# A change to a kernel

A Trainium2 kernel in Tile for eight cores. Each change is traced through the code before it is run; then its result is given, and at the end why.

## The inputs

From the reference program:

~~~python
kernel_name = 'mk_rec_standalone_d1_rec_r8_2bf238'
_drawn_inputs = setup_float32
def setup_float32(seed: int=0):
    np.random.seed(seed)
    _w = jnp.asarray
    def _rec_inputs():
        import jax
        import jax.numpy as jnp
        _rk = jax.random.key(0)
        r_behavior_emb = -0.000161372 + 0.999968 * jax.random.normal(jax.random.fold_in(_rk, 1), (512, 200, 128), jnp.float32)
        r_candidate_emb = 0.00222621 + 0.99962 * jax.random.normal(jax.random.fold_in(_rk, 2), (512, 128), jnp.float32)
        return (r_behavior_emb, r_candidate_emb)
    r_behavior_emb, r_candidate_emb = _rec_inputs()
    def _L0_rec_setup():
        import jax, jax.numpy as jnp
        import numpy as np
        B, S, E = (512, 200, 128)
        ATT_H, MLP_H = (128, 256)
        def _glorot(key, shape):
            fan_in, fan_out = (shape[0], shape[1])
            lim = np.sqrt(6.0 / (fan_in + fan_out)).astype(np.float32)
            return jax.random.uniform(key, shape, jnp.float32, -lim, lim)
        key = jax.random.key(0)
        ks = jax.random.split(key, 10)
        return {'behavior_emb': jax.random.normal(ks[0], (B, S, E), jnp.float32), 'candidate_emb': jax.random.normal(ks[1], (B, E), jnp.float32), 'fc1_w': _glorot(ks[2], (2 * E, ATT_H)), 'fc1_b': jnp.zeros((ATT_H,), jnp.float32), 'fc2_w': _glorot(ks[3], (ATT_H, 1)), 'fc2_b': jnp.zeros((1,), jnp.float32), 'mlp1_w': _glorot(ks[4], (2 * E, MLP_H)), 'mlp1_b': jnp.zeros((MLP_H,), jnp.float32), 'mlp2_w': _glorot(ks[5], (MLP_H, 1)), 'mlp2_b': jnp.zeros((1,), jnp.float32)}
    _L0_rec_all = _L0_rec_setup()
    _L0_rec_in = {k: v for k, v in _L0_rec_all.items() if k in ('fc1_w', 'fc1_b', 'fc2_w', 'fc2_b', 'mlp1_w', 'mlp1_b', 'mlp2_w', 'mlp2_b')}
    del _L0_rec_all
    return {'r_behavior_emb': r_behavior_emb, 'r_candidate_emb': r_candidate_emb, 'L0_rec_fc1_w': _L0_rec_in['fc1_w'], 'L0_rec_fc1_b': _L0_rec_in['fc1_b'], 'L0_rec_fc2_w': _L0_rec_in['fc2_w'], 'L0_rec_fc2_b': _L0_rec_in['fc2_b'], 'L0_rec_mlp1_w': _L0_rec_in['mlp1_w'], 'L0_rec_mlp1_b': _L0_rec_in['mlp1_b'], 'L0_rec_mlp2_w': _L0_rec_in['mlp2_w'], 'L0_rec_mlp2_b': _L0_rec_in['mlp2_b']}
def setup_float32(seed=0):
    import zlib
    import numpy as np
    out = dict(_drawn_inputs(seed))
    spreads = {'L0_rec_fc1_b': (0.0, 0.8), 'L0_rec_mlp1_b': (0.0, 0.1)}
    factors = {}
    for name, (base, spread) in spreads.items():
        noise = np.random.default_rng([zlib.crc32(name.encode()), seed]).standard_normal(out[name].shape)
        drawn = base * np.exp(spread * noise) if base else spread * noise
        out[name] = jnp.asarray(drawn.astype(out[name].dtype))
    for name, factor in factors.items():
        out[name] = (out[name] * factor).astype(out[name].dtype)
    return out
def setup_inputs():
    return {k: jnp.asarray(v).astype(jnp.bfloat16) for k, v in setup_float32(0).items()}
~~~

## The kernel

This version passes the check below.

~~~python
from contextlib import ExitStack
from concourse import mybir
F32 = mybir.dt.float32
BF16 = mybir.dt.bfloat16
ALU = mybir.AluOpType
ACTF = mybir.ActivationFunctionType
AX = mybir.AxisListType
ET = mybir.EngineType
NG = 4
NC_ = 25
NCP = 26
SPLITS = [[5, 6, 3, 5, 6], [8, 6, 6, 5], [7, 6, 7, 5], [6, 6, 4, 4, 4, 1]]
BATCHES = [(0,), (1,), (2,), (3,), (4,), (5,), (6,), (7, 8), (9, 10), (11, 12), (13, 14), (15, 16), (17, 18)]
TBANK = ['ph', 'ph', 'l', 'h', 'l', 'h', 'l', 'two', 'two', 'two', 'two', 'two', 'two']
COPY_SB = (3, 5, 7, 9, 11, 13, 15, 16, 17, 18)
LOADS = [[5, 6, 3, 5, 6], [8, 6, 6, 5], [13, 12], [9, 8, 8]]
TOGETHER = [(0,), (1,), (2,), (3,)]
WPOS = 2
POOL_A = (0, 2)
ORDER = (
    "T0 c0 T1 pcT F0 c1 cc pcc T2 neg T3 H0 c2 negx F1 c3 T4 H1 F2 T5 c4 S0 H2 T6 c5 F3 c6 F4 b3 S1 H4 T7 "
    "S2 F5 c7 H3 F6 b5 T8 H6 S3 c8 S4 F7 H5 F8 b7 T9 H8 s0 S6 c9 F9 H7 F10 m00 b9 m01 T10 H10 S7 c10 F11 "
    "m02 H9 F12 b11 T11 H12 S8 S5 c11 F13 H11 s1 F14 b13 m10 m03 m11 T12 H14 S10 e0 S12 F15 c12 A0 S9 m12 "
    "S11 b15 H13 F16 S14 m20 b16 H15 r0 F17 W0 m21 m13 b17 m22 F18 H16 S13 S15 V0 b18 m23 H17 e1 Z e2 H18 "
    "S16 A1 S17 r1 A2 B2 S18 K m30 R0 W1 m31 V1 m32 m33 r2 W2 e3 R1 V2 r3 A3 B3 C3 W3 R2 X3 Q0 D3 V3 R3 "
    "Q2 x0 Q3 y0 x1 l0 y1 g0 l1 g1 "
)
def input_shard_spec():
    ax = ("core_a", "core_b", "hbm")
    return {"r_behavior_emb": (ax, None, None), "r_candidate_emb": (ax, None)}
def kernel(tc, ins, outs):
    nc = tc.nc
    x = ins["r_behavior_emb"]
    cand = ins["r_candidate_emb"]
    fc1w, fc1b = ins["L0_rec_fc1_w"], ins["L0_rec_fc1_b"]
    fc2w = ins["L0_rec_fc2_w"]
    m1w, m1b = ins["L0_rec_mlp1_w"], ins["L0_rec_mlp1_b"]
    m2w, m2b = ins["L0_rec_mlp2_w"], ins["L0_rec_mlp2_b"]
    out = outs[0]
    xg = x[:, :, :].flatten().rearrange("(g p c e) -> g p c e", g=NG, p=128, c=NC_)
    sbs = []
    for g in range(NG):
        c0 = 0
        for n in SPLITS[g]:
            sbs.append((g, c0, n))
            c0 += n
    NS = len(sbs)
    with (
        tc.sbuf_pool(name="const", bufs=1) as cp,
        tc.sbuf_pool(name="xt", bufs=8) as xtp,
        tc.sbuf_pool(name="hr", bufs=18) as hrp,
        tc.sbuf_pool(name="hb", bufs=8) as hbp,
        tc.sbuf_pool(name="sm", bufs=4) as smp,
        tc.psum_pool(name="ph", bufs=2) as php,
        tc.psum_pool(name="ps", bufs=2) as psp,
        ExitStack() as two_banks,
        tc.manual_schedule(engines={ET.PE, ET.DVE, ET.Activation, ET.SP, ET.Pool}),
    ):
        xs = [cp.tile([128, NC_, 128], BF16, name=f"x{g}") for g in range(NG)]
        cnd = cp.tile([64, 128], BF16, name="cnd")
        wfc1 = cp.tile([128, 2, 128], BF16, name="wfc1")
        b1 = cp.tile([128, 1], BF16, name="b1")
        w2 = cp.tile([128, 1], BF16, name="w2")
        mb = cp.tile([128, 257], BF16, name="mb")
        mw2 = cp.tile([128, 2], BF16, name="mw2")
        wm1 = cp.tile([128, 2, 256], BF16, name="wm1")
        loads = []
        for g in range(NG):
            c0 = 0
            for n in LOADS[g]:
                loads.append((g, c0, n))
                c0 += n
        for i, (g, c0, n) in enumerate(loads):
            if i == WPOS:
                nc.sync.dma_start(out=wfc1[:], in_=fc1w[:, :].rearrange("(t e) h -> e t h", t=2))
            nc.sync.dma_start(out=xs[g][:, c0:c0 + n, :], in_=xg[g, :, c0:c0 + n, :])
        ones = cp.tile([128, 128], BF16, name="ones")
        ident = cp.tile([128, 128], BF16, name="ident")
        maskx = cp.tile([128, 16, NCP], BF16, name="maskx")
        nc.vector.memset(ones[:], 1.0)
        nc.vector.memset(ident[:], 0.0)
        nc.vector.memset(maskx[:], 1.0)
        nc.vector.memset(mb[:], 0.0)
        t1 = [cp.tile([128, 32], F32, name=f"t1_{k}") for k in range(NG)]
        Es = [cp.tile([128, NCP], BF16, name=f"E{k}") for k in range(NG)]
        for k in range(NG):
            nc.vector.memset(t1[k][:], 0.0)
            nc.vector.memset(Es[k][:], 0.0)
        nc.gpsimd.dma_start(out=cnd[:], in_=cand[:, :])
        nc.gpsimd.dma_start(out=b1[:], in_=fc1b[:].rearrange("(p o) -> p o", o=1))
        nc.gpsimd.affine_select(out=ident[:], in_=ident[:], pattern=[[-1, 128]], base=0, channel_multiplier=1,
                                compare_op=ALU.not_equal, fill=1.0)
        nc.gpsimd.dma_start(out=w2[:], in_=fc2w[:, :])
        nc.gpsimd.affine_select(out=maskx[:], in_=maskx[:], pattern=[[-8, 16], [0, NCP]], base=0, channel_multiplier=1,
                                compare_op=ALU.is_ge, fill=0.0)
        nc.gpsimd.affine_select(out=maskx[:], in_=maskx[:], pattern=[[8, 16], [0, NCP]], base=7, channel_multiplier=-1,
                                compare_op=ALU.is_ge, fill=0.0)
        def load_mlp():
            nc.gpsimd.dma_start(out=wm1[:], in_=m1w[:, :].rearrange("(t e) h -> e t h", t=2))
            nc.gpsimd.dma_start(out=mb[0:1, 0:256], in_=m1b[:].rearrange("(o f) -> o f", o=1))
            nc.gpsimd.dma_start(out=mw2[:], in_=m2w[:, :].rearrange("(t p) o -> p (t o)", p=128), allow_slow_non_contiguous=True)
            nc.gpsimd.dma_start(out=mb[0:1, 256:257], in_=m2b[:].rearrange("(p o) -> p o", o=1))
        warm = psp.tile([128, 512], F32, name="S")
        def warm_up(n):
            wmov = ones[:].rearrange("p (o f) -> p o f", o=1).broadcast_to([128, n, 128])
            nc.tensor.matmul(warm[:, :128 * n].rearrange("p (o f) -> p o f", o=n), ones[:], wmov, start=True, stop=True)
        for n in (4, 4, 4, 4, 2):
            warm_up(n)
        candT = cp.tile([128, 64], BF16, name="candT")
        negx = cp.tile([128, 64, 8], BF16, name="negx")
        negc = cp.tile([128, 64], F32, name="negc")
        XT, HR, SP = {}, {}, {}
        TP = {}
        open_pool = []
        def pool2(kind):
            if not open_pool or open_pool[-1][0] != kind:
                two_banks.close()
                open_pool.append((kind, two_banks.enter_context(tc.psum_pool(name=kind, bufs=1))))
            return open_pool[-1][1]
        def st_T(j):
            ks = BATCHES[j]
            chunks = [(sbs[k][0], sbs[k][1] + i) for k in ks for i in range(sbs[k][2])]
            bank = TBANK[j]
            if bank in ("l", "h"):
                pt = pool2("pxt").tile([128, 8, 128], BF16, name="lo" if bank == "l" else "hi")[:]
                for i, (g, c) in enumerate(chunks):
                    nc.tensor.transpose(pt[:, i, :], xs[g][:, c, :], ident[:])
                TP[j] = [pt.rearrange("p c (o r) -> p o c r", o=1)]
                return
            if bank == "lh":
                pt = [pool2("pxt").tile([128, 16, 64], BF16, name=nm)[:] for nm in ("lo", "hi")]
                TP[j] = [t.rearrange("p (o c) r -> p o c r", o=1) for t in pt]
            else:
                both = php.tile([128, 2, 16, 64], BF16, name="ph") if bank == "ph" else pool2("pxt2").tile([128, 2, 16, 64], BF16, name="both")
                pt = [both[:, 0], both[:, 1]]
                TP[j] = [both[:]]
            for i, (g, c) in enumerate(chunks):
                for h in range(2):
                    q = slice(64 * h, 64 * h + 64)
                    nc.tensor.transpose(pt[h][:, i, :], xs[g][q, c, :], ident[q, q])
        def st_c(j):
            ks = BATCHES[j]
            m = sum(sbs[k][2] for k in ks)
            xt = xtp.tile([128, 16, 128], BF16, name="xt")
            w = 128 // len(TP[j])
            for h, pt in enumerate(TP[j]):
                xo = xt[:, :m, w * h:w * h + w].rearrange("p c (o r) -> p o c r", o=pt.shape[1])
                nc.scalar.copy(xo.bitcast(F32), pt[:, :, :m, :].bitcast(F32))
            i = 0
            for k in ks:
                XT[k] = (xt, i)
                i += sbs[k][2]
        PH, HB = {}, {}
        def st_F(k):
            g, c0, n = sbs[k]
            ph = php.tile([128, 8, 128], F32, name="ph")
            for j in range(0, n, 4):
                m = min(4, n - j)
                nc.tensor.matmul(ph[:, j:j + m, :], wfc1[:, 0, :], XT[k][0][:, XT[k][1] + j:XT[k][1] + j + m, :], start=True, stop=True)
            PH[k] = ph
        def st_b(k):
            n = sbs[k][2]
            HB[k] = hbp.tile([128, 8, 128], BF16, name="hb")
            nc.scalar.copy(HB[k][:, :n, :], PH[k][:, :n, :])
        def st_H(k):
            g, c0, n = sbs[k]
            hr = HR[k] = hrp.tile([128, 8, 128], BF16, name="hr")
            if k in COPY_SB:
                nb = negx[:, 16 * g:16 * g + 16, :].rearrange("p (o b) q -> p o (b q)", o=1).broadcast_to([128, n, 128])
                nc.vector.tensor_tensor(hr[:, :n, :], HB[k][:, :n, :], nb, ALU.max)
            else:
                nb = negc[:, 16 * g:16 * g + 16].rearrange("p (o b q) -> p o b q", o=1, q=1).broadcast_to([128, n, 16, 8])
                nc.vector.tensor_tensor(hr[:, :n, :].rearrange("p c (b q) -> p c b q", q=8),
                                        PH[k][:, :n, :].rearrange("p c (b q) -> p c b q", q=8), nb, ALU.max)
        left = [len(s) for s in SPLITS]
        def st_S(k):
            g, c0, n = sbs[k]
            first = g not in SP
            if first:
                SP[g] = psp.tile([128, 512], F32, name="S")
            left[g] -= 1
            for j in range(n):
                nc.tensor.matmul(SP[g][:, c0 + j:c0 + j + 1], HR[k][:, j, :], w2[:], start=first and j == 0,
                                 stop=left[g] == 0 and j == n - 1, skip_group_check=True)
        def st_s(g):
            ssb = smp.tile([128, NC_], F32, name="ssb")
            nc.scalar.copy(ssb[:], SP[g][:, :NC_])
            SP[g] = ssb
        NM, R, MQ, M4, RF, A_ = {}, {}, {}, {}, {}, {}
        def lead(g):
            return next((c[-1], c.index(g)) for c in TOGETHER if g in c)
        def sm_0(g):
            k, i = lead(g)
            nc.vector.tensor_reduce(t1[k][:, i:i + 1], SP[g][:, :NC_], AX.X, ALU.max, negate=True)
        def sm_1(g):
            MQ[g] = smp.tile([128, 32], F32, name="t2")
            nc.vector.transpose(MQ[g][:], t1[g][:])
        def sm_2(g):
            M4[g] = smp.tile([128, 4], F32, name="m4")
            nc.vector.tensor_reduce(M4[g][:], MQ[g][:].rearrange("p (b q) -> p b q", q=8), AX.X, ALU.min)
        def sm_3(g):
            NM[g] = smp.tile([128, 32], F32, name="t4")
            nc.vector.transpose(NM[g][:], M4[g][:].rearrange("p (b q) -> p b q", q=1).broadcast_to([128, 4, 8]))
        def sm_e(g):
            k, i = lead(g)
            R[g] = smp.tile([128, 1], F32, name="r")
            nc.scalar.activation(Es[g][:, :NC_], SP[g][:, :NC_], ACTF.Exp, bias=NM[k][:, i:i + 1], accum_out=R[g][:])
        un = [cp.tile([128, 48], BF16, name="un0"), cp.tile([128, 16], BF16, name="un1")]
        def st_A(g):
            A_[g] = cp.tile([128, 16, NCP], BF16, name=f"A{g}")
            a_part(g, 0, (NCP, NCP, 13, 6)[g])
        def st_B(g):
            a_part(g, 6, 12) if g == NG - 1 else a_part(g, 13, NCP)
        def st_C(g):
            a_part(g, 12, NCP)
        def a_part(g, a, b):
            eng = nc.gpsimd if g in POOL_A else nc.vector
            eb = Es[g][:].rearrange("p (o c) -> p o c", o=1).broadcast_to([128, 16, NCP])
            eng.tensor_tensor(A_[g][:, :, a:b], eb[:, :, a:b], maskx[:, :, a:b], ALU.mult)
        def st_r(g):
            RF[g] = cp.tile([128, 16], BF16, name=f"rf{g}")
            if g in POOL_A:
                nc.gpsimd.tensor_scalar(RF[g][:], maskx[:, :, 0], R[g][:], None, ALU.mult)
            else:
                nc.scalar.activation(RF[g][:], maskx[:, :, 0], ACTF.Copy, scale=R[g][:])
        UB = {}
        def u_of(g):
            if g < 2:
                if "01" not in UB:
                    UB["01"] = pool2("pu").tile([128, 2, 64], F32, name="lo")
                t = UB["01"]
                return t[:, 0, 16 * g:16 * g + 16], t[:, 1, 16 * g:16 * g + 16]
            if g not in UB:
                UB[g] = pool2("pu").tile([128, 16], F32, name="hi")
            if g == 2:
                return UB[g][:, 0, 0:16], UB[g][:, 1, 0:16]
            return UB[g][:], SP[g][:, 32:48]
        def ws_pe(g, a, b):
            for c in range(a, b):
                nc.tensor.matmul(u_of(g)[0], xs[g][:, c, :], A_[g][:, :, c], start=(c == 0), stop=(c == NC_ - 1))
        def st_D(g):
            nc.tensor.matmul(u_of(g)[1], ones[:], RF[g][:], start=True, stop=True, skip_group_check=True)
        def st_W(g):
            ws_pe(g, 0, 13 if g < NG - 1 else 6)
        def st_X(g):
            ws_pe(g, 6, 12)
        def st_V(g):
            ws_pe(g, 13 if g < NG - 1 else 12, NC_)
            if g < NG - 1:
                st_D(g)
        rc = cp.tile([128, 64], F32, name="rc")
        def cols(g):
            return slice(0, 32) if g == 0 else slice(16 * g, 16 * g + 16)
        def st_R(g):
            nc.vector.reciprocal(rc[:, 16 * g:16 * g + 16], u_of(g)[1])
        def st_Q(g):
            nc.vector.tensor_tensor(un[0][:, cols(g)] if g < 3 else un[1][:], UB["01"][:, 0, 0:32] if g == 0 else u_of(g)[0], rc[:, cols(g)], ALU.mult)
        CC = {}
        def cand_op(o):
            if o == "pcT":
                CC["T"] = psp.tile([128, 64], BF16, name="S")
                nc.tensor.transpose(CC["T"][:], cnd[:], ident[:64, :64])
            elif o == "cc":
                nc.vector.tensor_copy(candT[:], CC["T"][:])
            elif o == "pcc":
                CC["c"] = psp.tile([128, 64], F32, name="S")
                nc.tensor.matmul(CC["c"][:], wfc1[:, 1, :], candT[:], start=True, stop=True)
            elif o == "neg":
                nc.vector.tensor_scalar(negc[:], CC["c"][:], b1[:], -1.0, ALU.add, ALU.mult)
            elif o == "negx":
                nc.gpsimd.tensor_copy(negx[:], negc[:].rearrange("p (b q) -> p b q", q=1).broadcast_to([128, 64, 8]))
                load_mlp()
        MLP = {}
        PART = [(0, 48), (48, 64)]
        def st_Z(_):
            pa = php.tile([128, 2, 512], F32, name="ph")
            pb = php.tile([128, 2, 512], F32, name="ph")
            MLP["pz"] = [pa[:, 0, 0:96].rearrange("p (t b) -> p t b", t=2), pb[:, 0, 0:32].rearrange("p (t b) -> p t b", t=2)]
            MLP["pl"] = [pa[0:1, 1, 0:48], pb[0:1, 0, 64:80]]
            UB[2] = pb[:, 1, 0:128].rearrange("p (t b) -> p t b", t=2)
            MLP["z"] = [cp.tile([128, 2, b - a], BF16, name=f"z{a}") for a, b in PART]
            MLP["lg"] = cp.tile([1, 64], BF16, name="lg")
            for i, (a, b) in enumerate(PART):
                one = ones[:, 0:b - a]
                for t in range(2):
                    p = MLP["pz"][i][:, t, :]
                    nc.tensor.matmul(p, wm1[:, 1, 128 * t:128 * t + 128], candT[:, a:b], start=t == 0, stop=False, skip_group_check=True)
                    nc.tensor.matmul(p, mb[:, 128 * t:128 * t + 128], one, start=False, stop=False, skip_group_check=True)
        def st_K(_):
            for i, (a, b) in enumerate(PART):
                nc.tensor.matmul(MLP["pl"][i], mb[:, 256:257], ones[:, 0:b - a], start=i == 0, stop=False, skip_group_check=True)
        def st_x(i):
            a, b = PART[i]
            for t in range(2):
                nc.tensor.matmul(MLP["pz"][i][:, t, :], wm1[:, 0, 128 * t:128 * t + 128], un[i][:], start=False, stop=True, skip_group_check=True)
        def st_y(i):
            nc.scalar.activation(MLP["z"][i][:], MLP["pz"][i], ACTF.Relu)
        def st_l(i):
            for t in range(2):
                nc.tensor.matmul(MLP["pl"][i], mw2[:, t:t + 1], MLP["z"][i][:, t, :], start=False, stop=t == 1, skip_group_check=True)
        def st_g(i):
            a, b = PART[i]
            nc.scalar.copy(MLP["lg"][:, a:b], MLP["pl"][i])
        SM = [sm_0, sm_1, sm_2, sm_3]
        one_op = {"T": st_T, "c": st_c, "F": st_F, "b": st_b, "H": st_H, "S": st_S, "s": st_s, "e": sm_e, "A": st_A, "B": st_B, "C": st_C, "X": st_X, "r": st_r, "D": st_D,
                  "W": st_W, "V": st_V, "R": st_R, "Z": st_Z, "K": st_K, "Q": st_Q,
                  "x": st_x, "y": st_y, "l": st_l, "g": st_g}
        for o in ORDER.split():
            if o in ("pcT", "cc", "pcc", "neg", "negx"):
                cand_op(o)
            elif o[0] == "m":
                SM[int(o[2])](int(o[1]))
            else:
                one_op[o[0]](int(o[1:] or 0))
        lg = MLP["lg"]
        every = cp.tile([1, 8, 64], BF16, name="every")
        with tc.collective(replica_groups=[list(range(8))], shared_outs=[every[:]], sems=1) as cc:
            (recv,) = cc.sems
            inc = cc.remote_dma_broadcast_einops(every[:], lg[:], remote_sem=recv, repeat="R p f -> S p R f")
            cc.wait_inc(recv, inc, acquire=[every[:]])
        nc.sync.dma_start(out=out[:].rearrange("(o f) -> o f", o=1), in_=every[:].rearrange("p r f -> p (r f)"))
~~~

## The check

Each version is built for the chip and then run in the instruction-level simulator with its race detector on. The run must end, and the outputs must be finite and agree with the reference within bounds. A version can fail by a data race, a semaphore race, a deadlock, NaN or inf, wrong values, a read of memory that it has not written, or a refusal by the build. The simulator fills memory that was never written with NaN and refuses most reads of bytes that still belong to an earlier tile. Tile gives a tile its slot at its first write; tiles of one tag take their slots in the order in which the code first writes them, while other ready work may be reordered; a deadlock over slots is found when the kernel is built.

## Change 1, to the kernel above

~~~diff
--- before.py
+++ after.py
@@ -22,8 +22,8 @@
     "S2 F5 c7 H3 F6 b5 T8 H6 S3 c8 S4 F7 H5 F8 b7 T9 H8 s0 S6 c9 F9 H7 F10 m00 b9 m01 T10 H10 S7 c10 F11 "
     "m02 H9 F12 b11 T11 H12 S8 S5 c11 F13 H11 s1 F14 b13 m10 m03 m11 T12 H14 S10 e0 S12 F15 c12 A0 S9 m12 "
     "S11 b15 H13 F16 S14 m20 b16 H15 r0 F17 W0 m21 m13 b17 m22 F18 H16 S13 S15 V0 b18 m23 H17 e1 Z e2 H18 "
-    "S16 A1 S17 r1 A2 B2 S18 K m30 R0 W1 m31 V1 m32 m33 r2 W2 e3 R1 V2 r3 A3 B3 C3 W3 R2 X3 Q0 D3 V3 R3 "
-    "Q2 x0 Q3 y0 x1 l0 y1 g0 l1 g1 "
+    "S16 A1 S17 r1 A2 B2 S18 K m30 W1 m31 V1 m32 m33 r2 W2 R1 e3 V2 r3 A3 B3 C3 R0 W3 R2 X3 D3 V3 R3 Q0 "
+    "Q3 Q2 x1 x0 y1 y0 l1 l0 g1 g0 "
 )
 def input_shard_spec():
     ax = ("core_a", "core_b", "hbm")
~~~

### Trace

1. The diff changes only the two last strings of `ORDER`. In order:
 - `R0` leaves its place before `W1` and lands between `C3` and `W3` (VectorE, reads bank `UB["01"]`, writes `rc[:, 0:16]`).
 - `R1` moves from after `e3` to before it (same bank, writes `rc[:, 16:32]`).
 - `Q0` moves from before `D3` to after `R3` (writes `un[0][:, 0:32]`).
 - The tail becomes `Q0 Q3 Q2 x1 x0 y1 y0 l1 l0 g1 g0`; it touches `un`, `pz`, `pl`, `z`, `lg`. Shapes, pools and tags are unaltered.

2. Does each name exist at the new trace points? `R0` and `R1` call `u_of`, whose `"01"` entry was made at `W0`. `W2` ahead of `R1` uses `UB[2]`, assigned in `st_Z`. `x1` uses `un[1]`, a `cp` tile. `RF[3]` is set by `r3`, before `D3`. `UB[3]` is still first made by `W3`. All names hold.

3. Is the data of `R0` still intact after the delay? `D0` writes `t[:, 1, 0:16]`, columns 64 to 79 of the bank. `W1`/`V1` write columns 16 to 31, c = 0 with `start`, c = 12 midway, c = 24 with `stop`; `D1` writes columns 80 to 95. None overlaps 64 to 79. The `start` flags clear the bank's written-bits, but by the Trainium skill's PSUM page they clear bits, not data, and bytes not written stay readable. `Q0` also reads columns 0 to 31 after `D1` cleared the bits, by the same rule.

4. Does a read now fall inside an open accumulation group of that bank? `R1` comes after `V1`, which ends in `stop=(c == NC_ - 1)` and then `st_D(1)` with `stop=True`. `R0` is later still. The group open around `R1` is that of `W2`, in `pb` bank 1, another bank. `R2` is read with `W3` open, in the `hi` bank.

5. Can the late readers of `lo` meet a reused slot? `W3` makes `pool2("pu").tile([128, 16], F32, name="hi")`: its own tag, so its first write does not need `lo` released. No later `pool2` call names another kind, so `two_banks.close()` does not run again. The bank lives through `Q0`.

6. Reciprocals: `R1` fills `rc` 16:32, `R0` fills 0:16, `R2` fills 32:48, `R3` fills 48:64. `Q0` reads `rc[:, 0:32]`, after both of its writers. `Q3` reads 48:64 after `R3`; `Q2` reads 32:48 after `R2`. `Q0` and `Q2` cover `un[0]` columns 0:32 and 32:48, all 48, before `x0`. `Q3` covers the 16 columns of `un[1]` before `x1`. No unwritten byte is read.

7. Does swapping `x1` and `x0` disturb the written-bits? `pz[1]` is `pb` bank 0, columns 0 to 31; `pz[0]` is `pa` bank 0. Both `st_x` matmuls have `start=False`, so they clear nothing and add to the sums seeded by `st_Z`. `pl[1]`, `pb` bank 0 columns 64 to 79, was seeded by `st_K` with `start=False` onto bits cleared by `st_Z`; nothing later starts a group in that bank. `l1` therefore adds to the bias, and `l0` does so in `pa` bank 1.

8. Bank conflicts in the tail: `Q2` reads `pb` bank 1 while `x1` writes bank 0, disjoint. `y1` reads `pb` bank 0 while `x0` writes `pa` bank 0, disjoint. `y0` reads `pa` bank 0, and `l1` needs `z` from `y1`, so it follows that read of its bank. `g1` reads `pl[1]` after `l1`, while `l0` writes `pa` bank 1. Same-bank pairs carry data dependencies or Tile's bank tracking.

9. Is there a cycle? VectorE runs `R1 A3 B3 C3 R0 R2 R3 Q0 Q3 Q2`; TensorE `W1 V1 W2 V2 W3 X3 D3 V3 x1 x0 l1 l0`; ScalarE `e3 r3 y1 y0 g1 g0`. Every wait points to an item earlier in `ORDER`: `R1` on `D1`, `W3` on `A3`, `R3` on `D3`, `x0` on `Q2`. The allocation order of `ph`, `S` and the `smp` tags is unchanged.

10. `g1` writes `lg[:, 48:64]` and `g0` writes `lg[:, 0:48]`; the broadcast is traced after both and reads all 64.

11. No fault was met. The riskiest new access is `R0` reading its denominators after two later `start` flags in the bank; disjoint columns and a bit-only clear close it. The forecast is that the version passes.

Verdict before the run: it passes the check (chance of passing: 95 in 100).

### Result

The version passed the check.

## Why change 1 passed

A near version read memory that it had not written, or went out of bounds:

~~~text
concourse.bass_interp.WorkerFailure: Worker process crashed during simulation: 1 (exit code 1), 2 (exit code 1), 3 (exit code 1), 4 (exit code 1), 5 (exit code 1), 6 (exit code 1), 7 (exit code 1), 8 (exit code 1)
Worker 1 raised RuntimeError: Attempt to read data for psum tensor S_605 (id: 37) accessed memory that's potentially conflicting with
- S_220 (line 266, id: 6)
(The other workers' errors are in this exception's `raised`, and on stderr.)
~~~

From that version to this one:

~~~diff
--- before.py
+++ after.py
@@ -23,6 +23,6 @@
     "m02 H9 F12 b11 T11 H12 S8 S5 c11 F13 H11 s1 F14 b13 m10 m03 m11 T12 H14 S10 e0 S12 F15 c12 A0 S9 m12 "
     "S11 b15 H13 F16 S14 m20 b16 H15 r0 F17 W0 m21 m13 b17 m22 F18 H16 S13 S15 V0 b18 m23 H17 e1 Z e2 H18 "
-    "S16 A1 S17 r1 A2 B2 S18 K m30 W1 m31 V1 m32 m33 r2 W2 R1 e3 V2 r3 A3 B3 C3 R2 W3 R0 X3 R3 D3 V3 Q3 "
-    "Q0 Q2 x1 x0 y1 y0 l1 l0 g1 g0 "
+    "S16 A1 S17 r1 A2 B2 S18 K m30 W1 m31 V1 m32 m33 r2 W2 R1 e3 V2 r3 A3 B3 C3 R0 W3 R2 X3 D3 V3 R3 Q0 "
+    "Q3 Q2 x1 x0 y1 y0 l1 l0 g1 g0 "
 )
 def input_shard_spec():
~~~

The most fragile spot is the denominator of group 3. `u_of(3)` returns `SP[g][:, 32:48]` as its second operand, a slice of a PSUM tile of tag `S`. In that tile `st_S` writes only columns 0 to 24 (`c0 + j`, with 25 chunks), so columns 32 to 47 hold nothing of the tile until `st_D(3)` writes them. `st_V` issues `st_D` only when `g < NG - 1`, so for group 3 the writer is the separate token `D3`. `R3` is the reader: `nc.vector.reciprocal(rc[:, 16 * g:16 * g + 16], u_of(g)[1])`.

The new order has `D3 V3 R3`, so the write is traced first and Tile makes the read wait for it.

The near version has `X3 R3 D3`, and its reciprocal reads the slice with no write before it. The message says a read of `S_605` touched memory conflicting with `S_220`. Both are tag-`S` tiles; `S_605` must be `SP[3]`, since `R3` is the only token moved between the two versions that reads a tile of this tag; `S_220` is likely an earlier holder of that slot. The deciding rule comes from the checker: most reads of bytes that still belong to an earlier tile are refused, and so was this one by VectorE.

The other moves hold too: `R0` reads columns 64 to 79, which no later matmul writes, and `Q0` follows both `R0` and `R1`.

The trace in hindsight. Step 9 decided it with `R3` on `D3`, backed by step 2, which puts `RF[3]` before `D3`. The weak place is step 6: it says `R3` fills `rc` columns 48 to 64 and that no unwritten byte is read, without naming who writes `SP[3][:, 32:48]`, the very bytes the near version read too early. Step 11 chose `R0` as the riskiest access; that risk is real and is closed properly in step 3, but the near version's run points to `R3` instead. The result settles in the simulator the late `R0` and `Q0` reads and the swapped tail, and at the build the absence of a slot deadlock; a run on a chip is not run.

To carry over. When a reordering moves tokens of an order string, find for each PSUM read the token that writes exactly those columns, especially where one group's writer is a separate token (`D3`) while the others get it inside another step.
